# A change to a kernel

A Trainium2 kernel in raw Bass. Each change is traced through the code before it is run; then its result is given, and at the end why.

## The inputs

The reference program's inputs, by name, type and shape:

~~~text
L0_attn_a_up_x: float32 [8, 256, 128]
L0_attn_a_W_up: float32 [128, 256]
L0_attn_a_b_up: float32 [256]
L0_attn_a_conv_w: float32 [128, 3]
L0_attn_a_conv_b: float32 [128]
L0_attn_a_W_delta: float32 [128, 128]
L0_attn_a_b_delta: float32 [128]
L0_attn_a_W_B: float32 [128, 64]
L0_attn_a_b_B: float32 [64]
L0_attn_a_W_C: float32 [128, 64]
L0_attn_a_b_C: float32 [64]
L0_attn_a_A_log: float32 [128, 64]
L0_attn_a_D_skip: float32 [128]
L0_attn_a_W_down: float32 [128, 128]
L0_attn_a_b_down: float32 [128]
L0_attn_b_Wq: float32 [128, 128]
L0_attn_b_Wk: float32 [128, 128]
L0_attn_b_Wv: float32 [128, 128]
L0_attn_b_Wo: float32 [128, 128]
L0_attn_b_bo: float32 [128]
L0_ffn_Wqkv: float32 [6, 128, 3072]
L0_ffn_q_scale: float32 [6, 64]
L0_ffn_k_scale: float32 [6, 64]
L0_ffn_Wo: float32 [6, 1024, 128]
L0_ffn_ln_g: float32 [6, 128]
L0_ffn_ln_b: float32 [6, 128]
L0_ffn_W1: float32 [6, 128, 682]
L0_ffn_b1: float32 [6, 682]
L0_ffn_W2: float32 [6, 341, 128]
L0_ffn_b2: float32 [6, 128]
L1_attn_a_beta: float32 [16]
L1_attn_a_Wq: float32 [128, 128]
L1_attn_a_bq: float32 [128]
L1_attn_a_Wk: float32 [128, 128]
L1_attn_a_bk: float32 [128]
L1_attn_a_Wv: float32 [128, 128]
L1_attn_a_bv: float32 [128]
L1_attn_a_Wo: float32 [128, 128]
L1_attn_a_bo: float32 [128]
L1_attn_b_Wq: float32 [128, 128]
L1_attn_b_Wk: float32 [128, 128]
L1_attn_b_Wv: float32 [128, 128]
L1_attn_b_Wo: float32 [128, 128]
L1_attn_b_bo: float32 [128]
L1_ffn_w_gate: float32 [352, 128]
L1_ffn_w_up: float32 [352, 128]
L1_ffn_w_down: float32 [128, 352]
~~~

## The kernel

This version passes the check below. Parts that the changes do not touch are left out, as marked.

~~~python
from contextlib import ExitStack
import numpy as np
import concourse.bass as bass
from concourse import mybir
F32 = mybir.dt.float32
BF16 = mybir.dt.bfloat16
U32 = mybir.dt.uint32
ACT = mybir.ActivationFunctionType
ALU = mybir.AluOpType
AX = mybir.AxisListType
P = 128
B, L, C = 8, 256, 128
T = B * L
TT = T // P
BANK = 512
LN_EPS = 1e-5
def view(ap, dims, off=0):
    return bass.AP(ap.tensor, ap.offset + off, [list(ap.ap[0])] + [list(d) for d in dims])
def need(eng, sem, value):
    if isinstance(value, int) and value <= 0:
        return
    eng.wait_ge(sem, value)
class Mem:
    def __init__(self, nc, tag):
        self.nc, self.tag, self.ctx = nc, tag, ExitStack()
    def __enter__(self):
        self.ctx.__enter__()
        return self
    def __exit__(self, *a):
        return self.ctx.__exit__(*a)
    def sb(self, name, shape, dt=F32):
        return self.ctx.enter_context(self.nc.sbuf_tensor(f"{self.tag}_{name}", shape, dt))
    def ps(self, name, shape, dt=F32):
        return self.ctx.enter_context(self.nc.psum_tensor(f"{self.tag}_{name}", shape, dt))
    def block(self):
        return self.ctx.enter_context(self.nc.Block())
class Net:
    def __init__(self, nc, dram, out, root):
        self.nc, self.d, self.out, self.root = nc, dram, out, root
        self.xT = root.sb("xT", [P, B, L])
        self.zT = root.sb("zT", [P, B, L])
        self.ident = root.sb("ident", [P, P])
        self.identb = root.sb("identb", [P, P], BF16)
        self.center = root.sb("center", [P, P])
        self.mean = root.sb("mean", [P, 1])
        self.ones = root.sb("ones", [P, P])
        self.pick = root.sb("pick", [P, BANK // P, P])
        self.w_gate_up = root.sb("w_gate_up", [P, 2, 352])
        self.w_down4 = root.sb("w_down4", [P, 3, C])
        self.in_use = []
        self.past = []
    def sem(self, name):
        self.in_use.append(self.nc.alloc_semaphore(name))
        return self.in_use[-1]
    def next_sublayer(self):
        self.past, self.in_use = self.in_use, []
    def release_past(self):
        for sem in self.past:
            self.nc.release_semaphore(sem)
        self.past = []
def load_stream(net):
    nc = net.nc
    with Mem(nc, "load") as m:
        xtok = m.sb("xtok", [P, TT, C])
        ptr = [m.ps(f"ptr{i}", [P, BANK]) for i in range(4)]
        x_in, ident_ok, turned, const_ok = (net.sem(f"load_{n}") for n in ("x_in", "ident_ok", "turned", "const_ok"))
        block = m.block()
        @block.sync
        def _(sp):
            sp.dma_start(xtok[:, :, :], net.d["x"].rearrange("b (h p) c -> p (b h) c", p=P)).then_inc(x_in, 16)
        @block.gpsimd
        def _(pool):
            nc.gpsimd.memset(net.ident[:, :], 0.0).then_inc(const_ok, 1)
            nc.gpsimd.memset(net.mean[:, :], 1.0 / C)
            nc.gpsimd.memset(net.ones[:, :], 1.0)
            pool.wait_ge(const_ok, 1)
            nc.gpsimd.affine_select(out=net.ident[:, :], in_=net.ident[:, :], compare_op=ALU.not_equal, fill=1.0,
                                    base=0, pattern=[[-1, P]], channel_multiplier=1).then_inc(ident_ok, 1)
        @block.tensor
        def _(pe):
            pe.wait_ge(ident_ok, 1)
            pe.wait_ge(x_in, 16)
            for t in range(TT):
                ins = nc.tensor.transpose(ptr[t // 4][:, t % 4 * P:(t % 4 + 1) * P], xtok[:, t, :], net.ident[:, :])
                if t % 4 == 3:
                    ins.then_inc(turned, 1)
        @block.scalar
        def _(act):
            act.wait_ge(ident_ok, 1)
            nc.scalar.activation(net.identb[:, :], net.ident[:, :], ACT.Copy)
        @block.vector
        def _(dve):
            dve.wait_ge(ident_ok, 1)
            nc.vector.tensor_scalar(net.center[:, :], net.ident[:, :], 1.0 / C, None, ALU.subtract)
            for j in range(BANK // P):
                nc.vector.tensor_reduce(net.pick[:, j, :], view(net.ident[:, :], [[0, P], [P * P // BANK, BANK // P]], j), AX.X, ALU.add)
            for q in range(4):
                dve.wait_ge(turned, q + 1)
                nc.vector.tensor_copy(net.xT[:, 2 * q:2 * q + 2, :].rearrange("p b l -> p (b l)"), ptr[q][:, :])
def store_stream(net):
    nc = net.nc
    with Mem(nc, "store") as m:
        xtok = m.sb("xtok", [P, TT, C])
        ptr = [m.ps(f"ptr{i}", [P, BANK]) for i in range(4)]
        turned, copied, stored = (net.sem(f"store_{n}") for n in ("turned", "copied", "stored"))
        out_v = net.out.rearrange("b (h p) c -> p (b h) c", p=P)
        block = m.block()
        @block.tensor
        def _(pe):
            for t in range(TT):
                ins = nc.tensor.transpose(ptr[t // 4][:, t % 4 * P:(t % 4 + 1) * P],
                                          net.xT[:, t // 2, t % 2 * P:(t % 2 + 1) * P], net.ident[:, :])
                if t % 4 == 3:
                    ins.then_inc(turned, 1)
        @block.vector
        def _(dve):
            for q in range(4):
                dve.wait_ge(turned, q + 1)
                nc.vector.tensor_copy(xtok[:, 4 * q:4 * q + 4, :].rearrange("p t c -> p (t c)"), ptr[q][:, :]).then_inc(copied, 1)
        @block.sync
        def _(sp):
            for q in range(4):
                sp.wait_ge(copied, q + 1)
                sp.dma_start(out_v[:, 4 * q:4 * q + 4, :], xtok[:, 4 * q:4 * q + 4, :]).then_inc(stored, 16)
            sp.wait_ge(stored, 64)
SEED = float(0x5F3759DF)
ROOT_STEPS = 10
def inverse_root(nc, dve, sem, done, x, y, t):
    nc.vector.tensor_scalar(y[0].bitcast(U32), x.bitcast(U32), -0.5, SEED, ALU.mult, ALU.add).then_inc(sem, 1)
    for i in range(3):
        old, new = y[i % 2], y[(i + 1) % 2]
        dve.wait_ge(sem, done + 3 * i + 1)
        nc.vector.scalar_tensor_tensor(t[0], old, -0.5, old, ALU.mult, ALU.mult).then_inc(sem, 1)
        dve.wait_ge(sem, done + 3 * i + 2)
        nc.vector.tensor_tensor(t[1], t[0], x, ALU.mult).then_inc(sem, 1)
        dve.wait_ge(sem, done + 3 * i + 3)
        nc.vector.scalar_tensor_tensor(new, t[1], 1.5, old, ALU.add, ALU.mult).then_inc(sem, 1)
def pool_root_step(nc, step, x, y, t):
    if step == 0:
        return nc.gpsimd.tensor_scalar(y[0].bitcast(U32), x.bitcast(U32), -0.5, SEED, ALU.mult, ALU.add)
    i, part = divmod(step - 1, 4)
    old, new = y[i % 2], y[(i + 1) % 2]
    if part == 0:
        return nc.gpsimd.tensor_tensor(t[0], old, old, ALU.mult)
    if part == 1:
        return nc.gpsimd.tensor_tensor(t[1], t[0], x, ALU.mult)
    if part == 2:
        return nc.gpsimd.tensor_scalar(t[0], t[1], -0.5, 1.5, ALU.mult, ALU.add)
    return nc.gpsimd.tensor_tensor(new, t[0], old, ALU.mult)
def pool_root_step(nc, step, x, y, t):
    if step == 0:
        return nc.gpsimd.tensor_scalar(y[0].bitcast(U32), x.bitcast(U32), -0.5, SEED, ALU.mult, ALU.add)
    i, part = divmod(step - 1, 4)
    old, new = y[i % 2], y[(i + 1) % 2]
    if part == 0:
        return nc.gpsimd.tensor_tensor(t[0], old, old, ALU.mult)
    if part == 1:
        return nc.gpsimd.tensor_tensor(t[1], t[0], x, ALU.mult)
    if part == 2:
        return nc.gpsimd.tensor_scalar(t[0], t[1], -0.5, 1.5, ALU.mult, ALU.add)
    return nc.gpsimd.tensor_tensor(new, t[0], old, ALU.mult)
def warm(nc, net, bank, count):
    for _ in range(count):
        nc.tensor.matmul(bank, net.identb[:, :], view(net.identb[:, :], [[0, BANK // P], [1, P]]), start=True, stop=True)
def normalise(net, tag, prefetch, beside_pool=None, beside_dve=None):
    nc = net.nc
    with Mem(nc, f"{tag}_ln") as m:
        NT = BANK // P
        NC = T // BANK
        GAP = P // NC
        sq = m.sb("sq", [P, T])
        var = m.sb("var", [P, NC, NT])
        root = [m.sb(f"root{i}", [P, P]) for i in range(2)]
        tmp = [m.sb(f"tmp{i}", [P, NC, NT]) for i in range(2)]
        rootT = m.sb("rootT", [P, P])
        p_cen = m.ps("p_cen", [P, NC, BANK])
        p_bc = m.ps("p_bc", [P, NC, BANK])
        p_var, p_rootT, p_idle = p_bc[:, NC - 1, 0:P], p_bc[:, NC - 2, 0:P], p_bc[:, 0, :]
        cleared, centred, squared, summed, roots, turned, copied, spread = (
            net.sem(f"{tag}_ln_{n}") for n in ("cleared", "centred", "squared", "summed", "roots", "turned", "copied", "spread"))
        x = net.xT[:, :, :].rearrange("p b l -> p (b l)")
        z = net.zT[:, :, :].rearrange("p b l -> p (b l)")
        part = lambda t, q: t[:, q * BANK:(q + 1) * BANK]
        by_tile = lambda t: t.rearrange("p (q c) -> p q c", c=GAP)[:, :, 0:NT]
        block = m.block()
        @block.sync
        def _(sp):
            prefetch(sp)
        @block.gpsimd
        def _(pool):
            for r in root:
                nc.gpsimd.memset(r[:, :], 0.0).then_inc(cleared, 1)
            for sem in net.past:
# ... lines 194 to 199 stand in the diff
                nc.tensor.matmul(p_cen[:, q, :], net.center[:, :], part(x, q), start=True, stop=True).then_inc(centred, 1)
            def variance(q):
                pe.wait_ge(squared, q + 1)
                for j in range(NT):
                    t, at = NT * q + j, GAP * q + j
                    ins = nc.tensor.matmul(p_var[:, at:at + 1], sq[:, t * P:(t + 1) * P], net.mean[:, :], start=True, stop=True)
                return ins
            centre(0)
            centre(1)
            for q in range(NC):
                if q + 2 < NC:
                    centre(q + 2)
# ... lines 212 to 218 stand in the diff
                for j in range(NT):
                    for q in pair:
                        rows = slice(GAP * q, GAP * (q + 1))
                        ins = nc.tensor.matmul(p_bc[:, q, j * P:(j + 1) * P], net.pick[rows, j, :], rootT[rows, :], start=True, stop=True)
                ins.then_inc(spread, 1)
        @block.scalar
        def _(act):
            for q in range(NC):
                act.wait_ge(centred, q + 1)
                nc.scalar.activation(part(sq, q), p_cen[:, q, :], ACT.Square).then_inc(squared, 1)
            for q in range(NC):
                nc.scalar.activation(part(z, q), p_cen[:, q, :], ACT.Copy)
            act.wait_ge(turned, 1)
            nc.scalar.activation(rootT[:, :], p_rootT, ACT.Copy).then_inc(copied, 1)
        @block.vector
        def _(dve):
# ... lines 235 to 244 stand in the diff
                nc.vector.tensor_tensor(part(z, q), part(z, q), p_bc[:, q, :], ALU.mult)
    net.release_past()
def softplus_exp(nc, act, s, t, chunks):
    part = lambda n, c: t[n][:, c * BANK:(c + 1) * BANK]
    for c in chunks:
        act.wait_ge(s["mag_ready"], c + 1)
        nc.scalar.activation(part("ex", c), part("mag", c), ACT.Exp, scale=-1.0).then_inc(s["ex_ready"], 1)
def softplus_ln(nc, act, s, t, chunks):
    part = lambda n, c: t[n][:, c * BANK:(c + 1) * BANK]
    for c in chunks:
        act.wait_ge(s["w1_ready"], c + 1)
        nc.scalar.activation(part("lnw", c), part("w", c), ACT.Ln).then_inc(s["lnw_ready"], 1)
def softplus_dve(nc, dve, s, t, chunks, out):
    part = lambda n, c: t[n][:, c * BANK:(c + 1) * BANK]
    for c in chunks:
        dve.wait_ge(s["pre_ready"], c + 1)
        nc.vector.scalar_tensor_tensor(part("mag", c), part("pre", c), -1.0, part("pre", c), ALU.mult, ALU.max).then_inc(s["mag_ready"], 1)
    for c in chunks:
        dve.wait_ge(s["ex_ready"], c + 1)
        nc.vector.tensor_scalar(part("w", c), part("ex", c), 1.0, None, ALU.add).then_inc(s["w1_ready"], 1)
        dve.wait_ge(s["w1_ready"], c + 1)
        nc.vector.scalar_tensor_tensor(part("err", c), part("w", c), -1.0, part("ex", c), ALU.add, ALU.subtract).then_inc(s["err_ready"], 1)
    for c in chunks:
        dve.wait_ge(s["lnw_ready"], c + 1)
        dve.wait_ge(s["err_ready"], c + 1)
        nc.vector.tensor_tensor(part("tail", c), part("lnw", c), part("err", c), ALU.subtract).then_inc(s["tail_ready"], 1)
        dve.wait_ge(s["tail_ready"], c + 1)
        nc.vector.scalar_tensor_tensor(out(c), part("pre", c), 0.0, part("tail", c), ALU.max, ALU.add).then_inc(s["sp_ready"], 1)
DI, NS, TAPS = 128, 64, 3
NQ = T // BANK
SEQ_Q = BANK // L
def mamba(net, tag):
    nc, d = net.nc, net.d
    p_ = "L0_attn_a_"
    with Mem(nc, tag) as m:
        delta = m.sb("delta", [P, B, L])
        x = m.sb("x", [P, B, L])
        u = m.sb("u", [P, B, L])
        sr = m.sb("sr", [P, B, L])
        a_neg = m.sb("a_neg", [P, NS])
        w_down = m.sb("w_down", [P, C])
        d_skip = m.sb("d_skip", [P, 1])
        b_down = m.sb("b_down", [P, 1])
        parts = [m.sb(f"parts{i}", [3 * 32, 2, T], BF16) for i in range(2)]
        pick = m.sb("pick", [3 * 32, 32], BF16)
        w_up = m.sb("w_up", [P, 2 * DI])
        w_delta = m.sb("w_delta", [P, DI])
        w_bc = m.sb("w_bc", [P, 2 * NS])
        cols = m.sb("cols", [P, 8])
        a_log = m.sb("a_log", [P, NS])
        w_in, cols_in = net.sem(f"{tag}_w_in"), net.sem(f"{tag}_cols_in")
        def prefetch(sp):
            for dst, name in ((w_up[:, :], "W_up"), (w_delta[:, :], "W_delta"), (w_bc[:, 0:NS], "W_B"), (w_bc[:, NS:], "W_C"),
                              (w_down[:, :], "W_down"), (a_log[:, :], "A_log")):
                sp.dma_start(dst, d[p_ + name]).then_inc(w_in, 16)
            with nc.allow_non_contiguous_dma(reason="biases, one word per partition"):
                word = lambda name, a, b: d[p_ + name][a:b].rearrange("(p o) -> p o", o=1)
                for dst, src in ((cols[:, 0:1], word("b_up", 0, DI)), (cols[:, 1:2], word("b_up", DI, 2 * DI)), (cols[:, 2:3], word("conv_b", 0, DI)),
                                 (cols[:, 3:4], word("b_delta", 0, DI)), (cols[0:NS, 4:5], word("b_B", 0, NS)), (cols[NS:, 4:5], word("b_C", 0, NS)),
                                 (cols[:, 5:8], d[p_ + "conv_w"]), (d_skip[:, :], word("D_skip", 0, DI)), (b_down[:, :], word("b_down", 0, C))):
                    sp.dma_start(dst, src).then_inc(cols_in, 16)
        normalise(net, tag, prefetch)
        with Mem(nc, f"{tag}_in") as mi:
            a_exp = mi.sb("a_exp", [P, NS])
            left = mi.sb("left", [P, B, L + TAPS - 1])
            c0 = mi.sb("c0", [P, 2, BANK])
            c1 = mi.sb("c1", [P, 2, BANK])
            c2 = mi.sb("c2", [P, 2, BANK])
            rest = [mi.sb(f"rest{i}", [P, T]) for i in range(3)]
            low = [mi.sb(f"low{i}", [P, T], BF16) for i in range(3)]
            sp_ = {n: mi.sb(f"sp_{n}", [P, T]) for n in ("pre", "mag", "ex", "w", "err", "lnw", "tail")}
            p_left, p_right, p_delta, p_bc = ([mi.ps(f"p_{n}{i}", [P, BANK]) for i in range(2)] for n in ("left", "right", "delta", "bc"))
            names = ("pad_ok up_ready left_ready right_ready conv0 conv1 conv2 x_ready delta_up pre_ready "
                     "bc_up bc_ready low0 low1 low2 rest1 rest2 parts_in a_ready mag_ready ex_ready w1_ready err_ready lnw_ready tail_ready sp_ready").split()
            s = {n: net.sem(f"{tag}_{n}") for n in names}
            z = net.zT[:, :, :].rearrange("p b l -> p (b l)")
            flat = lambda t: t[:, :, :].rearrange("p b l -> p (b l)")
            part = lambda t, q: t[:, q * BANK:(q + 1) * BANK]
            chunk = lambda t, q: part(flat(t), q)
            block = mi.block()
            @block.sync
            def _(sp):
                for own in range(2):
                    cols_own = slice(own * T // 2, (own + 1) * T // 2)
                    for k in range(3):
                        sp.wait_ge(s[f"low{k}"], NQ // 2 * (own + 1))
                        for half in range(2):
                            for i in range(2):
                                rows = slice(64 * i + 32 * half, 64 * i + 32 * half + 32)
                                sp.dma_start(parts[i][32 * k:32 * k + 32, half, cols_own], low[k][rows, cols_own]).then_inc(s["parts_in"], 16)
# ... lines 335 to 486 left out
        with Mem(nc, f"{tag}_scan") as ms:
# ... lines 488 to 490 left out
            ALL = CH * NS
# ... lines 492 to 527 left out
            def _(pe):
                def spread_b(g):
# ... lines 530 to 533 left out
                    nc.tensor.matmul(p_b[g % 2][:, :], view(pick[:, n % 32:n % 32 + 1], [[0, P]]), parts[0][:, n // 32, q * BANK:(q + 1) * BANK],
                                     start=True, stop=True).then_inc(s["b_spread"], 1)
                def spread_c(g):
# ... lines 537 to 543 left out
                    nc.tensor.matmul(p_c[g % 2][:, :], view(pick[:, n % 32:n % 32 + 1], [[0, P]]), parts[1][:, n // 32, q * BANK:(q + 1) * BANK],
                                     start=True, stop=True).then_inc(s["c_spread"], 1)
                def add_y(g):
                    half, c = divmod(g, ALL)
                    if half and c < CH:
# ... lines 549 to 613 left out
            def _(dve):
# ... lines 615 to 631 left out
                def finish(half):
                    for j in range(CH):
                        q = CH * half + j
                        dve.wait_ge(s["summed"], sums_through[ALL * (half + 1) - CH + j])
# ... lines 636 to 679 left out
def local_transformer(net, tag):
    nc, d = net.nc, net.d
    with Mem(nc, tag) as m:
# ... lines 683 to 704 left out
        def prefetch(sp):
# ... lines 706 to 712 left out
            with nc.allow_non_contiguous_dma(reason="biases, one word per partition"):
                b1 = d["L0_ffn_b1"]
                for half in range(2):
                    for j in range(3):
                        sp.dma_start(cols[0:FT[j], :, 3 * half + j:3 * half + j + 1],
                                     b1[:, half * DIN + j * P:half * DIN + j * P + FT[j]].rearrange("k (p o) -> p k o", o=1)).then_inc(s["cols_in"], 16)
# ... lines 719 to 732 left out
        def scaled_rope(k):
            for which in range(2):
                own = qkscale[:, k, which, :]
                nc.gpsimd.tensor_tensor(rope[:, k, :, 2 * which, :], rope0[:, :, 2 * which, :],
                                        view(own, [[0, 2], [1, DH]]), ALU.mult)
                nc.gpsimd.tensor_tensor(rope[:, k, :, 2 * which + 1, :].rearrange("p t (a c) -> p t a c", a=2),
                                        rope0[:, :, 2 * which + 1, :].rearrange("p t (a c) -> p t a c", a=2),
                                        view(own, [[0, 2], [-DH // 2, 2], [1, DH // 2]], DH // 2),
# ... lines 741 to 782 left out
        var = m.sb("var", [P, 2])
# ... lines 784 to 862 left out
        def _(pool):
# ... lines 864 to 866 left out
            def scale(a, par, u):
                pool.wait_ge(s["root_steps"], ROOT_ALL * a + ROOT_ALL)
                pool.wait_ge(s["summed"], QK_UNITS * a + u + 1)
                r = view(rinv[:, u * 8:(u + 1) * 8], [[1, 8], [0, DH]])
                nc.gpsimd.tensor_tensor(heads8(qk[:, u, :]), heads8(qk[:, u, :]), r, ALU.mult).then_inc(s["scaled"], 1)
            def root(a, par, step):
# ... lines 873 to 880 left out
            def norm_p(c, par, k):
                pool.wait_ge(s["sum_inv"], COUPLES * c + k // 2 + 1)
                at = pr[:, (NU * c + k) % PR_RING, :, WIN:WIN + KW]
                nc.gpsimd.tensor_tensor(at, at, view(rsum[:, k // 2, k % 2, 0:1], [[1, 4], [0, KW]]), ALU.mult).then_inc(s["weighted"], 1)
            def iteration(run):
# ... lines 886 to 903 left out
                run(root, 0, 0)
                run(root, 0, 1)
                run(root, 0, 2)
                run(root, 0, 3)
                run(root, 0, 4)
                run(root, 0, 5)
                run(root, 0, 6)
                run(root, 0, 7)
                run(root, 0, 8)
                run(root, 0, 9)
                run(root, 0, 10)
                run(root, 0, 11)
                run(root, 0, 12)
                run(root, 0, 13)
# ... lines 918 to 929 left out
        def _(pe):
# ... lines 931 to 959 left out
            def score(c, par, kk):
                t, half = couple(kk)
# ... lines 962 to 966 left out
                for i in range(4):
                    for h, low in ((0, 0), (1, 1), (0, 1), (1, 0)):
                        own, p, q = slice(h * DH, (h + 1) * DH), 4 * half + i, QB * (2 * t + low)
# ... lines 970 to 981 left out
            def weigh(c, par, kk):
                t, half = couple(kk)
# ... lines 984 to 987 left out
                for i in range(4):
                    for low in range(2):
                        for h in range(2):
                            ins = nc.tensor.matmul(ob[h * DH:(h + 1) * DH, i * P + low * QB:i * P + (low + 1) * QB],
                                                   v[:, par, V_BLOCK[2 * t + low], 2 * (4 * half + i) + h, :],
                                                   prT[:, kk % PT_RING, low, (4 * h + i) * QB:(4 * h + i + 1) * QB], start=True, stop=True)
                ins.then_inc(s["pv_ready"], 1)
            def turn_qk(b, par, j):
                banks = free_pair("qk", b, j)
                pe.wait_ge(s["scaled"], QK_UNITS * b + 2 * j + 2)
                for half in range(2):
                    for i in range(4):
                        for low in range(2):
                            rows, at = slice(low * QB, (low + 1) * QB), (4 * half + i) * QB
                            ins = nc.tensor.transpose(banks[low][:, at:at + QB], qk[rows, 2 * j + half, i * P:(i + 1) * P], net.ident[rows, rows])
# ... lines 1003 to 1026 left out
            def up(e, par, part):
# ... lines 1028 to 1034 left out
                for i, (half, j) in enumerate((((1, 0), (1, 1)), ((1, 2), (0, 0)), ((0, 1), (0, 2)))[part]):
                    ins = nc.tensor.matmul(fb[0:FT[j], i * L:(i + 1) * L], w1[:, half * DIN + j * P:half * DIN + j * P + FT[j]], xn[:, :],
# ... lines 1037 to 1190 left out
        def _(dve):
# ... lines 1192 to 1200 left out
            def rotate(a, par, u):
# ... lines 1202 to 1208 left out
                cosines = view(tabs, [[0, 8], [1, DH]])
                sines = view(tabs, [[0, 8], [DH // 2, 2], [1, DH // 2]], DH)
                nc.vector.tensor_tensor(heads8(qk[:, u, :]), heads8(bank[:, :]), cosines, ALU.mult)
                swapped = view(bank[:, :], [[DH, 8], [-DH // 2, 2], [1, DH // 2]], DH // 2)
# ... lines 1213 to 1233 left out
            def copy_o(c, par, kk):
                t, half = couple(kk)
# ... lines 1236 to 1240 left out
                nc.vector.tensor_copy(oT[:, 4 * half:4 * half + 4, t * P:(t + 1) * P],
# ... lines 1242 to 1250 left out
            def add_eps(e, par, _):
                dve.wait_ge(s["var_ready"], e + 1)
                need(dve, s["diag_ready"], e)
                nc.vector.tensor_scalar(var[:, :], fb[:, L:L + 2], LN_EPS, None, ALU.add)
                nc.vector.tensor_scalar(newton[:, :, :, 3], view(fb[:, L:L + 2], [[0, 2], [1, 2]]), LN_EPS, -0.5,
                                        ALU.add, ALU.mult).then_inc(s["var_in"], 1)
            def std(e, par, step):
                i, part = divmod(step - 1, 3)
                old, new = newton[:, i % 2, :, :], newton[:, (i + 1) % 2, :, 1:3]
                if step == 0:
                    dve.wait_ge(s["var_in"], e + 1)
                    ins = nc.vector.tensor_scalar(newton[:, 0, :, 1:3].bitcast(U32), view(var[:, :], [[1, 2], [0, 2]]).bitcast(U32), -0.5, SEED,
                                                  ALU.mult, ALU.add)
                else:
# ... lines 1265 to 1269 left out
                    else:
                        ins = nc.vector.tensor_reduce(new, view(old[:, 0, 0:2], [[7, 2], [0, 2], [1, 2]]), AX.X, ALU.mult)
# ... lines 1272 to 1351 left out
def dense_attention(net, tag):
# ... lines 1353 to 1357 left out
    with Mem(nc, tag) as m:
# ... lines 1359 to 1386 left out
        def _(pe):
# ... lines 1388 to 1390 left out
            def project(t):
                need(pe, s["qkv_ready"], t - 3)
                need(pe, s["prod_dve"], t - 3)
                tokens = view(net.zT[:, 0, 0:1], [[SLO, P]], t)
# ... lines 1395 to 1422 left out
        def _(act):
# ... lines 1424 to 1440 left out
            for q in range(4):
                act.wait_ge(s["turned"], q + 1)
                nc.scalar.activation(yT[:, :, 4 * q:4 * q + 4, :], view(bank[q][:, 0:1], [[SHI, B], [P, 4], [1, SHI]]), ACT.Copy).then_inc(s["yT_ready"], 1)
        def products(eng, t, a0, a1, keys):
            na = a1 - a0
            q = view(qkv[:, t, 0:1], [[1, HD], [HD, na], [0, NH]], a0 * HD)
            k = view(keys, [[1, HD], [0, na], [HD, NH]], C)
            return eng.tensor_tensor(pq[:, t % 2, :, a0:a1, :], q, k, ALU.mult)
        @block.gpsimd
        def _(pool):
# ... lines 1451 to 1454 left out
            def weigh(t):
                pool.wait_ge(s["exped"], t + 1)
                need(pool, s["u_ready"], t - 1)
                p = view(pr[:, t % 2, 0:1], [[NH, NH], [0, HD], [1, NH]])
                v = view(qkv[:, t, 0:1], [[0, NH], [1, HD], [HD, NH]], 2 * C)
                nc.gpsimd.tensor_tensor(view(pv[:, t % 2, 0:1], [[PR // NH, NH], [NH, HD], [1, NH]]), p, v, ALU.mult).then_inc(s["weighed"], 1)
# ... lines 1461 to 1467 left out
        def _(dve):
# ... lines 1469 to 1473 left out
            def maxima(t):
# ... lines 1475 to 1480 left out
                nc.vector.tensor_tensor(sh[:, t % 2, :].rearrange("p (a b) -> p a b", a=NH), rows, view(mx[:, t % 2, 0:1], [[1, NH], [0, NH]]),
# ... lines 1482 to 1493 left out
            def divide(t):
                dve.wait_ge(s["inverted"], t + 1)
                dve.wait_ge(s["u_ready"], t + 1)
                nc.vector.tensor_tensor(o_all[:, :, t, :], o[:, t % 2 * P:(t % 2 + 1) * P].rearrange("p (a c) -> p a c", c=HD),
                                        view(inv[:, t % 2, 0:1], [[1, NH], [0, HD]]), ALU.mult).then_inc(s["o_ready"], 1)
# ... lines 1499 to 1516 left out
def linear_attention(net, tag):
# ... lines 1518 to 1523 left out
    with Mem(nc, tag) as m:
# ... lines 1525 to 1628 left out
        def _(pool):
            q, k = qk[:, 0, :, :], qk[:, 1, :, :]
            for u, (step, r0, nr) in enumerate(UNITS_L):
# ... lines 1632 to 1635 left out
                nc.gpsimd.tensor_tensor(prod[:, u % 2, 0:nr, :], view(q[:, step, :], [[0, nr], [1, L]]), k[:, r0:r0 + nr, :],
# ... lines 1637 to 1646 left out
        def _(dve):
            nc.vector.tensor_reduce(of_head[:, :], net.ident[:, :].rearrange("p (a c) -> p a c", c=HD), AX.X, ALU.add).then_inc(s["heads_ok"], 1)
            dve.wait_ge(s["heads_ok"], 1)
            nc.vector.tensor_copy(blocks[:, :].rearrange("p (a c) -> p a c", c=HD), view(of_head[:, 0:1], [[1, NH], [0, HD]])).then_inc(s["blocks_ok"], 1)
# ... lines 1651 to 1702 left out
def per_block(ap):
    return view(ap, [[1, ap.shape[1]], [0, BL]])
# ... lines 1705 to 1950 left out
def head_attention(net, tag):
# ... lines 1952 to 1954 left out
    with Mem(nc, tag) as m:
# ... lines 1956 to 1989 left out
        def _(pe):
# ... lines 1991 to 1997 left out
            for t in range(SLO):
                ins = nc.tensor.matmul(bank[4 + t // 4][:, t % 4 * C:(t % 4 + 1) * C], view(net.zT[:, 0, 0:1], [[SLO, P]], t), w[:, 2, :],
# ... lines 2000 to 2020 left out
            for n in range(B):
                for half in range(2):
                    ins = nc.tensor.matmul(bank[n // 2][:, (n % 2 * 2 + half) * C:(n % 2 * 2 + half + 1) * C],
                                           vT[:, n, half * HALF:(half + 1) * HALF, :].rearrange("p b s -> p (b s)"), w[:, 3, :], start=True, stop=True)
# ... lines 2025 to 2031 left out
            for half in range(2):
                ins = nc.tensor.matmul(bank[6][:, P + half * P:P + (half + 1) * P], to_rows[:, half * P:(half + 1) * P],
# ... lines 2034 to 2036 left out
            for n in range(B):
                if n % 2 == 0:
                    pe.wait_ge(s["y_ready"], n // 2 + 1)
                for half in range(2):
                    ins = nc.tensor.matmul(bank[4 + n // 2][:, n % 2 * L:(n % 2 + 1) * L], y[:, n, half, :],
                                           mix[:, half, n, :, :].rearrange("p a s -> p (a s)"), start=(half == 0), stop=(half == 1))
# ... lines 2043 to 2046 left out
        def _(act):
# ... lines 2048 to 2050 left out
            for g in range(4):
                act.wait_ge(s["v_turned"], g + 1)
                nc.scalar.activation(vT[:, :, 4 * g:4 * g + 4, :], view(bank[g][:, 0:1], [[SHI, B], [P, 4], [1, SHI]]), ACT.Copy).then_inc(s["vT_ready"], 1)
# ... lines 2054 to 2062 left out
        def _(dve):
            nc.vector.tensor_reduce(of_head[:, :], net.ident[:, :].rearrange("p (a c) -> p a c", c=HD), AX.X, ALU.add).then_inc(s["masks_ok"], 1)
            nc.vector.tensor_reduce(of_chan[:, :], view(net.ident[:, 0:1], [[1, HD], [HD, NH]]), AX.X, ALU.add).then_inc(s["masks_ok"], 1)
            nc.vector.tensor_reduce(of_row[:, :], view(net.ident[:, 0:1], [[1, SHI], [SHI, HALF]]), AX.X, ALU.add).then_inc(s["masks_ok"], 1)
            nc.vector.tensor_copy(to_rows[:, :].rearrange("p (b s) -> p b s", s=SHI), view(net.ident[0:NH, 0:1], [[1, NH], [0, SHI]])).then_inc(s["masks_ok"], 1)
            for g in range(4):
                dve.wait_ge(s["v_up"], g + 1)
                nc.vector.tensor_copy(v_all[:, :, 4 * g:4 * g + 4, :], view(bank[4 + g][:, 0:1], [[HD, NH], [C, 4], [1, HD]])).then_inc(s["v_ready"], 1)
            dve.wait_ge(s["masks_ok"], 4)
            for g in range(2):
                dve.wait_ge(s["prod_ready"], g + 1)
                nc.vector.tensor_tensor(same_d[:, 4 * g:4 * g + 4, :, :].rearrange("p n b c -> p (n b) c"), bank[4 + g][:, :].rearrange("p (e c) -> p e c", c=HD),
                                        view(of_chan[:, 0:1], [[0, 4 * NH], [1, HD]]), ALU.mult).then_inc(s["same_ready"], 1)
# ... lines 2076 to 2078 left out
            every_b = lambda t: view(t[:, 0:1], [[1, B], [0, NH]])
# ... lines 2080 to 2090 left out
            for half in range(2):
                nc.vector.tensor_tensor(mix[:, half, :, :, :].rearrange("p n a s -> p (n a) s"), view(bank[6][:, 0:1], [[1, B * NH], [0, SHI]], P + half * P),
                                        view(of_row[:, 0:1], [[0, B * NH], [1, SHI]]), ALU.mult).then_inc(s["mix_ready"], 1)
# ... lines 2094 to 2099 left out
def program(nc, dram, out, sublayers=SUBLAYERS):
    with Mem(nc, "net") as root:
        net = Net(nc, dram, out, root)
        load_stream(net)
        run = {"mamba": mamba, "local0": local_transformer, "dense_attn": dense_attention, "local1": local_transformer,
               "linear_attn": linear_attention, "fp4_0": fp4_ffn, "head_attn": head_attention, "fp4_1": fp4_ffn}
# ... lines 2106 to 2109 left out
def shape_constants():
    dh, window, n, qk_scale = 64, 32, L, 8.0
    f32 = np.float32
    half = np.arange(0, dh, 2, dtype=f32)
    inv_freq = (f32(1.0) / np.power(f32(10000.0), half / f32(dh))).astype(f32)
    t = np.arange(n, dtype=f32)
    freqs = t[:, None] * inv_freq[None, :]
    base = (half + f32(0.4 * dh)) / f32(1.4 * dh)
# ... lines 2118 to 2140 left out
~~~

## The check

Each version is built for the chip and then run in the instruction-level simulator with its race detector on. The run must end, and the outputs must be finite and agree with the reference within bounds. A version can fail by a data race, a semaphore race, a deadlock, NaN or inf, wrong values, a read of memory that it has not written, or a refusal by the build. The simulator fills memory that was never written with NaN and refuses most reads of bytes that still belong to an earlier tile. The race detector takes semaphore waits and drains, with what follows from them, as order. Queue order serves between TensorE's matmuls and transposes, except in the row-tile case below; on another engine it does not order a compute instruction's write after an earlier compute instruction's read, whatever the distance. It also counts as data races, when nothing orders them, two engines on one PSUM bank and 32-partition quadrant, reads included; two matmuls from different row tiles of one tiling mode into one bank and quadrant; and two Pool instructions in which different Q7 cores both read or both write the same 16 partitions, the cores being counted from each operand's start partition. A wait on an engine's compute instruction covers its earlier compute instructions. Most reads of SBUF or PSUM bytes last written under another tensor's name are refused, padding included.

## Change 1, to the kernel above

~~~diff
--- before.py
+++ after.py
@@ -194,6 +194,8 @@
                 pool.sem_clear(sem)
             if beside_pool:
                 beside_pool(pool)
+            pool.wait_ge(roots, 1)
+            nc.gpsimd.tensor_scalar(by_tile(root[1][:, :]), var[:, :, :], -0.5, None, ALU.pow).then_inc(roots, 1)
         @block.tensor
         def _(pe):
             def centre(q):
@@ -212,7 +214,7 @@
                 ins = variance(q)
             ins.then_inc(summed, 1)
             warm(nc, net, p_idle, 8)
-            pe.wait_ge(roots, 1 + ROOT_STEPS)
+            pe.wait_ge(roots, 2)
             nc.tensor.transpose(p_rootT, root[1][:, :], net.ident[:, :]).then_inc(turned, 1)
             pe.wait_ge(copied, 1)
             for pair in ((0, 1), (2, 3)):
@@ -235,10 +237,8 @@
             if beside_dve:
                 beside_dve(dve)
             dve.wait_ge(summed, 1)
+            dve.wait_ge(cleared, 2)
             nc.vector.tensor_scalar(var[:, :, :], by_tile(p_var), LN_EPS, None, ALU.add).then_inc(roots, 1)
-            dve.wait_ge(cleared, 2)
-            dve.wait_ge(roots, 1)
-            inverse_root(nc, dve, roots, 1, var[:, :, :], [by_tile(r[:, :]) for r in root], [t[:, :, :] for t in tmp])
             dve.wait_ge(copied, 1)
             for q in range(NC):
                 dve.wait_ge(spread, q // 2 + 1)
~~~

### Trace

1. The diff, hunk by hunk.
 - Hunk 1 (Pool): after `beside_pool`, adds `pool.wait_ge(roots, 1)` and a `tensor_scalar` with `ALU.pow`. It reads `var`, writes `by_tile(root[1])` and increments `roots`.
 - Hunk 2 (PE): the threshold before the transpose of `root[1]` goes from `1 + ROOT_STEPS` = 11 to 2.
 - Hunk 3 (DVE): `dve.wait_ge(cleared, 2)` moves ahead of the `var` write. `dve.wait_ge(roots, 1)` and the `inverse_root` call go.

2. Shapes. NC = 2048/512 = 4, NT = 512/128 = 4, GAP = 128/4 = 32. `by_tile` turns [128, 128] into [128, 4, 32] and keeps columns 0:4, giving [128, 4, 4]. `var` is [P, 4, 4]. Tile q, j lands in column 32q + j: 0..3 first, 64..67 for q = 2, 96..99 last. These are the columns that `variance` uses through `at = GAP * q + j`. Output and input agree in shape, and each value lands in the column the transpose expects.

3. Which root buffer is final? In the old call three Newton steps ran on `y[i % 2]` to `y[(i + 1) % 2]`: 0→1, 1→0, 0→1. The result was in `root[1]`, which PE transposes. The new write also names `root[1]`. The count closes too: the old chain made 1 + 9 = 10 increments after the one on `var`, hence 11; now there are 1 + 1 = 2.

4. Does the Pool write of `root[1]` race with the Pool memset of `root[1]`? Queue order on Pool does not settle it: the race detector takes semaphore waits and drains, with what follows from them, as order, and queue order serves only between TensorE's matmuls and transposes. The chain is: both memsets do `.then_inc(cleared, 1)`, DVE does `dve.wait_ge(cleared, 2)` before the `var` write, that write does `.then_inc(roots, 1)`, and Pool does `pool.wait_ge(roots, 1)` before the pow. With the wait moved above the `var` write, the increment to 1 implies both memsets complete. The write-after-write is ordered. Both operands also start at partition 0, so each core stays on its own 16 partitions.

5. Is `var` written before Pool reads it? The DVE instruction that writes it carries the increment that Pool waits on. No later DVE instruction in this block writes `var`. `tmp` and `root[0]` are now idle apart from the memset of `root[0]`, and nothing reads them.

6. Can `roots` be met by the wrong increment? From 0, DVE is the only one that can act first, since Pool's increment lies behind its wait for 1. DVE gives 1, Pool gives 2, and PE waits for 2. The value 2 cannot come without the pow. A `wait_ge` of 1 on Pool is met only by DVE's increment. The clears in `net.past` name the previous sublayer's semaphores, not `roots`.

7. Does PE read complete data? The transpose reads all 128 columns: zeros from the memset and sixteen written ones. Waiting for 2 covers the pow and the earlier Pool memset. After that `turned`, `copied` and `spread` are unchanged.

8. Could a cycle arise? Pool waits for DVE; DVE waits for `cleared` (Pool's first two instructions) and `summed` (PE, which needs only `squared` from ACT). None of these needs the pow. DVE later waits for `copied`, which follows from PE and ACT after the pow, and Pool has nothing further to wait for. Bodies passed as `beside_pool` are left out; the mamba call passes none. In that call no cycle exists.

9. Removed DVE waits: `roots` ≥ 1 and the waits inside `inverse_root` guarded only that chain. The final multiply reads `z` and `p_bc` after `copied` and `spread`, as before. The `z` copies on ACT precede the `rootT` copy that raises `copied`, so that order stands.

10. Is the operand legal and the value right? `var` and `root[1]` are both SBUF, fp32; Pool touches no PSUM, which the Trainium skill forbids it. The call form matches other one-op `tensor_scalar` calls: scalar, `None`, op. The Trainium skill does not say which ALU operations Pool accepts, so acceptance of `ALU.pow` by the build remains open. Numerically, a variance plus 1e-5 is positive, so its power -0.5 is finite and equals the inverse root that Newton approximated.

11. Weighing: the riskiest new access is the Pool write over its own memset, closed by `dve.wait_ge(cleared, 2)` ahead of the increment of `roots`. The remaining doubt is a refusal of `pow` on Pool, which nothing printed supports. The forecast is a pass.

Verdict before the run: it passes the check (chance of passing: 80 in 100).

### Result

The version was refused by the build.

~~~text
AssertionError: tensor_scalar on nc.gpsimd: op0=pow and op1=bypass must each be one of bypass, add, subtract, mult, max, min, is_equal, is_gt, is_ge, is_le, is_lt, the Pool engine's TENSOR_SCALAR op set (neuron-cc: NCC_IXCG966 "Instruction engine check failed (Pool)"; a bit-vector op pair is a Vector-engine-only form there, NCC_IBIR766). not_equal and the bit-vector ops run on nc.vector.tensor_scalar; divide, pow, mod and abs_max on neither engine's tensor_scalar
  line 2108, in program: run[name](net, name)
  line 306, in mamba: normalise(net, tag, prefetch)
  line 189, in normalise: @block.gpsimd
  line 198, in _: nc.gpsimd.tensor_scalar(by_tile(root[1][:, :]), var[:, :, :], -0.5, None, ALU.pow).then_inc(roots, 1)
~~~

## Trying a fix

The build refuses the `tensor_scalar` that the change adds in `normalise`: `op0=pow` is not in Pool's set, which holds `mult` and `add`. The message gives line 198 in `_` as the call, reached from `mamba` at line 306. It also rules `pow` out on `nc.vector`, so moving the instruction back cannot save it. Step 10 left this acceptance open without settling it. A repair has to compute the inverse root on Pool with allowed operations. The printed `pool_root_step` does so: one seed step, then four steps for each Newton round. Three rounds make 1 + 3 * 4 = 13 steps and end in `root[1]`. Each step needs a wait on its predecessor's increment, and PE's threshold must become 1 + 13 = 14. No other printed call uses `ALU.pow`.

~~~diff
--- before.py
+++ after.py
@@ -195,6 +195,7 @@
             if beside_pool:
                 beside_pool(pool)
-            pool.wait_ge(roots, 1)
-            nc.gpsimd.tensor_scalar(by_tile(root[1][:, :]), var[:, :, :], -0.5, None, ALU.pow).then_inc(roots, 1)
+            for step in range(13):
+                pool.wait_ge(roots, 1 + step)
+                pool_root_step(nc, step, var[:, :, :], [by_tile(r[:, :]) for r in root], [t[:, :, :] for t in tmp]).then_inc(roots, 1)
         @block.tensor
         def _(pe):
@@ -215,5 +216,5 @@
             ins.then_inc(summed, 1)
             warm(nc, net, p_idle, 8)
-            pe.wait_ge(roots, 2)
+            pe.wait_ge(roots, 14)
             nc.tensor.transpose(p_rootT, root[1][:, :], net.ident[:, :]).then_inc(turned, 1)
             pe.wait_ge(copied, 1)
~~~

Every operation is now `mult` or `add`, so the refusal should go. Step 0 waits for the `var` write, which follows both memsets; each later step waits for the one before, covering the reuse of `tmp` and `root`. DVE gives 1 and Pool 13, matching PE's 14. No memory is added. The remaining risks are the uint32 seed on Pool and left-out `beside_pool` bodies whose waits may depend on later work; both look small. Chance of passing: 90 in 100.

The patched version passed the check.

The run confirms that the build accepts the thirteen steps on Pool and that the counts close at 14; the patched version was not run on a chip. The patch cures the refusal and keeps the root on Pool, but gives up the change's single instruction for a chain of waits. The cause's "rules `pow` out on `nc.vector`" is too wide: the message speaks of `tensor_scalar` alone. "Has to" is too strong as well: the old `inverse_root` on DVE, which the kernel used before the change, passes the check.

## Why change 1 failed

The rule comes from the message: an engine's `tensor_scalar` takes only the operations in that engine's set for this form. The `None` became `bypass`, which is allowed, so the opcode alone was at fault; operands, waits and counts play no part, since the assertion rises while the instruction is being built. Before the change, `inverse_root` gave `tensor_scalar` on DVE only `ALU.mult` and `ALU.add`, so these lines kept to the rule.

On a chip. The build refuses this version, so no program exists and nothing reaches a chip.

The trace in hindsight. Step 10 reached the right place and let it go. It checked that "The call form matches other one-op `tensor_scalar` calls", which tests the argument positions and not the operation, and left open whether `ALU.pow` is accepted. Step 11 then discounted that doubt as one "which nothing printed supports".

The printed code offered a hint: both root helpers work without a power, and seed the root with the `SEED` bit trick. That does not prove a refusal, but it made the opcode the riskiest item. Step 11 instead named the write over the memset, which step 4 had already closed. The deciding orderings and counts in steps 3, 4 and 6 hold. The patched version keeps that order and passes, and no second fault showed.

To carry over. When a change brings a new ALU operation to an engine, check the operation against that engine and that instruction form: `tensor_scalar` refuses `pow` on Pool and on the Vector engine alike, whatever the argument positions look like.
